# A change to a kernel

A Trainium2 kernel in raw Bass. Each change is traced through the code before it is run; then its result is given, and at the end why.

## The inputs

From the reference program:

~~~python
kernel_name = 'mk_vit_tower_d2_tok_img512_r4_66d335'
~~~

The reference program's inputs, by name, type and shape:

~~~text
x: float32 [8, 32, 32, 29]
L0_tok_W: float32 [29, 128]
L0_attn_Wq: float32 [128, 128]
L0_attn_bq: float32 [128]
L0_attn_Wk: float32 [128, 128]
L0_attn_bk: float32 [128]
L0_attn_Wv: float32 [128, 128]
L0_attn_bv: float32 [128]
L0_attn_Wo: float32 [128, 128]
L0_attn_bo: float32 [128]
L0_attn_gamma: float32 [128]
L0_attn_beta: float32 [128]
L0_ffn_attn_w: float32 [128, 1]
L0_ffn_attn_b: float32 [1]
L0_ffn_gate_w: float32 [128, 8]
L0_ffn_gate_b: float32 [8]
L0_ffn_w1: float32 [8, 128, 512]
L0_ffn_b1: float32 [8, 512]
L0_ffn_w2: float32 [8, 512, 128]
L0_ffn_b2: float32 [8, 128]
L1_attn_W_qkv: float32 [128, 384]
L1_attn_b_qkv: float32 [384]
L1_attn_W_proj: float32 [128, 128]
L1_attn_b_proj: float32 [128]
L1_ffn_Wr: float32 [128, 8]
L1_ffn_W1: float32 [8, 128, 512]
L1_ffn_b1: float32 [8, 512]
L1_ffn_W2: float32 [8, 512, 128]
L1_ffn_b2: float32 [8, 128]
~~~

## The kernel

This version passes the check below. Parts that the changes do not touch are left out, as marked.

~~~python
from contextlib import ExitStack
import concourse.bass as bass
from concourse import mybir
F32 = mybir.dt.float32
F32R = mybir.dt.float32r
BF16 = mybir.dt.bfloat16
I32 = mybir.dt.int32
U32 = mybir.dt.uint32
ALU = mybir.AluOpType
ACT = mybir.ActivationFunctionType
AX = mybir.AxisListType.X
P = 128
EPS = 1e-5
CH = 512
TPC = CH // P
ROW = P + 2
LIMIT = 60.0
class Tally:
    def __init__(self, start, parity=0):
        self.start, self.count, self.parity = start, 0, parity
    def next(self):
        self.count += 1
        return self.start + self.count
    def buffer(self):
        return (self.parity + self.count + 1) % 2
    def ends(self, count):
        assert self.count == count, (self.count, count)
class Core:
    def __init__(self, nc, ctx, tag):
        self.nc, self.ctx, self.tag = nc, ctx, tag
    def sb(self, name, shape, dt=F32):
        return self.ctx.enter_context(self.nc.sbuf_tensor(f"{self.tag}_{name}", shape, dt))
    def ps(self, name, shape):
        return self.ctx.enter_context(self.nc.psum_tensor(f"{self.tag}_{name}", shape, F32))
    def sem(self, name):
        return self.ctx.enter_context(self.nc.semaphore(f"{self.tag}_{name}"))
def split_f32r(nc, eng, hi, lo, src):
    nc.vector.tensor_copy(hi, src)
    eng.drain()
# ... lines 40 to 44 left out
def normalise(nc, dve, src, dst, stat, mv, veps, rs, var_done, rs_done, n, tiles=TPC):
# ... lines 46 to 51 left out
    nc.vector.tensor_scalar(veps[:, :], mv[:, :, 1], EPS, None, ALU.add).then_inc(var_done, 1)
    dve.wait_ge(rs_done, n)
    for i in range(tiles):
        last = nc.vector.tensor_scalar(dst(i), src(i), mv[:, i, 0:1], rs[:, i:i + 1], ALU.subtract, ALU.mult)
    return last
def moments(nc, dve, src, stat, mv, veps, var_done, tiles=TPC):
    for i in range(tiles):
        nc.vector.bn_stats(stat[:, i, :], src(i))
    dve.drain()
    for i in range(tiles):
        nc.vector.bn_aggr(mv[:, i, :], stat[:, i, :])
    dve.drain()
    nc.vector.tensor_scalar(veps[:, :], mv[:, :, 1], EPS, None, ALU.add).then_inc(var_done, 1)
def standardise(nc, src, dst, mv, rs, tiles=TPC):
# ... lines 66 to 71 stand in the diff
    KT = NH
    F = ins["xT"].shape[0]
    CPB = S // CH
    SCALE = float(DH) ** -0.5
# ... lines 76 to 82 stand in the diff
    UPP = 2 * KT
    BPP = UPP // 2
    assert T == NH == 8 and DH == 16 and CPB == 2
# ... lines 86 to 102 stand in the diff
        ks = [c.sb(f"ks{p}", [P, KT, HP * P], F32R) for p in range(2)]
        v = [c.sb(f"v{p}", [P, T, KT, 32]) for p in range(2)]
        n0 = [c.sb(f"n0{p}", [P, T, D]) for p in range(2)]
        xt = [c.sb(f"xt{p}", [F, S]) for p in range(2)]
# ... lines 107 to 121 left out
        most2, bound2, unsafe = c.sb("most2", [1, 2]), c.sb("bound2", [1, 1]), c.sb("unsafe", [1, 1], I32)
        parts = [c.sb(f"parts{p}", [D, 2, 2, HALF], F32R) for p in range(2)]
        stat_e, mv_e, veps_e, rs_e = c.sb("stat_e", [P, TPC, 6]), c.sb("mv_e", [P, TPC, 2]), c.sb("veps_e", [P, TPC]), c.sb("rs_e", [P, TPC])
        stat_f, mv_f, veps_f, rs_f = c.sb("stat_f", [P, TPC, 6]), c.sb("mv_f", [P, TPC, 2]), c.sb("veps_f", [P, TPC]), c.sb("rs_f", [P, TPC])
# ... lines 126 to 168 stand in the diff
        @block.sync
# ... lines 170 to 191 stand in the diff
            for i, n in enumerate(("Wq", "Wk", "Wv", "Wo")):
                sp.dma_start(w_raw[:, i, :], ins[n]).then_inc(w_in, 16)
            for i, n in enumerate(("bq", "bk")):
                sp.dma_start(bcol[:, i:i + 1], ins[n].rearrange("(d o) -> d o", o=1)).then_inc(w_in, 16)
            sp.dma_start(pieces_f[:, :], ins["pieces"]).then_inc(w_in, 16)
            for i, n in enumerate(("bv", "bo", "gamma", "beta", "attn_w")):
                sp.dma_start(brow[:, i, :], ins[n].rearrange("(o d) -> o d", o=1).broadcast_to([P, D])).then_inc(w_in, 16)
# ... lines 199 to 209 stand in the diff
                pool.wait_ge(var_e, b * CPB + (ch + 1))
                nc.gpsimd.tensor_tensor(rs_e[:, :], veps_e[:, :], half[:, 0:TPC], ALU.pow).then_inc(root_e, 1)
            def root_finish(b, half_, second):
                pool.wait_ge(var_f, b * 4 + (half_ * 2 + second + 1))
                nc.gpsimd.tensor_tensor(rs_f[:, :], veps_f[:, :], half[:, 0:TPC], ALU.pow).then_inc(root_f, 1)
            def embed_step(kind, ch, b):
                if kind == "E":
                    root_embed(b, ch)
                elif kind in ("q", "k"):
                    i = "qk".index(kind)
                    pool.wait_ge((qf_done, kf_done)[i], b * CPB + (ch + 1))
                    nc.gpsimd.tensor_tensor(sq[i][ch][:, :], qf[i][ch][:, :], qf[i][ch][:, :], ALU.mult).then_inc(sq_done, 1)
            def stream(b, half_):
                rows = [brow[:, i:i + 1, :].broadcast_to([P, TPC, D]) for i in (2, 3)]
                r = res[half_][:, :, :]
                tiles = bass.ds(b * T + half_ * TPC, TPC)
                pool.wait_ge(normal_done, b * 2 + (half_ + 1))
                nc.gpsimd.tensor_tensor(r, r, rows[0], ALU.mult)
                pool.drain()
                nc.gpsimd.tensor_tensor(r, r, rows[1], ALU.add)
                pool.drain()
                nc.gpsimd.tensor_tensor(H[:, tiles, :], H[:, tiles, :], r, ALU.add).then_inc(stream_done, 1)
            def finish(part, b, half_):
                if part == "add_bias":
                    root_finish(b, half_, 0)
                elif part == "normal":
                    stream(b, half_)
                elif part == "moments":
                    root_finish(b, half_, 1)
            def batch(b, par, prior, more):
                for m in range(BURSTS):
# ... lines 241 to 253 stand in the diff
                pool.drain()
                pool.sem_inc(cleared, 2)
# ... lines 256 to 266 stand in the diff
                for u in range(UNITS):
                    act.wait_ge(qk_done, b * UNITS + (u + 1))
                    act.wait_ge(pv_done, b * UNITS + (u + 1))
                    nc.scalar.activation(probs[u % NPR][:, :], psS[score_buffer(u)][:, :, :].rearrange("p a n -> p (a n)"),
                                         ACT.Exp).then_inc(exp_done, 1)
            act.sem_inc(kparts_out, 16)
            act.wait_ge(cleared, 2)
            for ch in range(CPB):
                redistribute(act, 0, 0, 1, ch)
            rounds(batch)
        @block.tensor
        def _(pe):
            def embed_step(kind, ch, b, par, ps):
                n = b * CPB + (ch + 1)
                if kind == "E":
                    pe.wait_ge(x_in[par], (b + (2 - par)) * 8)
# ... lines 283 to 285 left out
                    last.then_inc(emb_ps, 1)
# ... lines 287 to 291 left out
                elif kind in ("q", "k"):
                    pe.wait_ge(nt_done, n)
                    hi, lo, done = (wq_hi, wq_lo, q_ps) if kind == "q" else (wk_hi, wk_lo, k_ps)
                    product(nc, ps, hi[:, :], lo[:, :], nT_hi[ch][:, :], nT_lo[ch][:, :]).then_inc(done, 1)
# ... lines 296 to 305 left out
                    last.then_inc(v_ps, 1)
            def keys(b, par, h, kt, rows):
                hp, p = divmod(h, 2)
                return ks[par][64 * p:64 * p + rows, kt, hp * P:(hp + 1) * P]
# ... lines 310 to 316 stand in the diff
                        hp, p = divmod(h, 2)
                        rows, cols = slice(64 * p, 64 * p + KQ), slice(hp * P, (hp + 1) * P)
                        pe.wait_ge(pre_max, j * T + (b * (T * KT) + h + 1))
                        for a in range(2):
                            last = nc.tensor.matmul(psS[FREE[h % 2]][:, a, :], stage[rows, cols], ks[par][rows, 4 * a:4 * a + 4, cols],
                                                    start=True, stop=True)
                        last.then_inc(pre_qk, 1)
                pe.wait_ge(pre_max, (b + 1) * (T * KT) + 2)
                if read:
                    pe.wait_ge(psA_free, read)
                nc.tensor.transpose(psA[:, 0:P], negmax[:, :, :, :].rearrange("p q j h -> p (q j h)"), ident[:, :]).then_inc(gt_ps, 1)
                pe.wait_ge(gparts_done, b + 1)
            def rescue(b, par, read):
                pe.wait_ge(unsafe_done, b + 1)
                pe.sem_inc(waited, 1)
                with pe.If(pe.value_load(unsafe[0:1, 0:1], min_val=0, max_val=1)):
                    maximum(b, par, read)
# ... lines 334 to 342 stand in the diff
                    last = nc.tensor.matmul(psS[score_buffer(u)][:, p, :], ks[par][64 * p:64 * p + KG, kt, hp * P:(hp + 1) * P],
                                            queries(par, hp, p, a), start=True, stop=True)
                last.then_inc(qk_done, 1)
            def weigh(b, par, u):
                hp, rest = divmod(u, UPP)
                a, kt = divmod(rest, KT)
                if rest == 0:
                    pe.wait_ge(o_evac, b * HP + (hp + 1))
                for g in range(4):
                    p, cc = divmod(g, 2)
                    cols = p * CH + cc * HALF
# ... lines 354 to 371 stand in the diff
            def batch(b, par, prior, more):
                uses = psA_uses(b, prior)
                for m in range(BURSTS):
                    pe.wait_ge(exp_done, b * UNITS + (2 * m + 2))
                    if more and m == RESCUE:
                        rescue(b + 1, 1 - par, uses.next())
                        uses.count -= 1
# ... lines 379 to 394 stand in the diff
                if (kind, ch) == ("T", 0):
                    pe.wait_ge(wsplit, 1)
                if (kind, ch) == ("v", 0):
                    rescue(0, 0, 0)
                embed_step(kind, ch, 0, 0, FIRST_PS[kind, ch])
            pe.wait_ge(cleared, 2)
            for u in range(3):
# ... lines 402 to 411 stand in the diff
            dve.sem_inc(pre_qk, 1)
            dve.sem_inc(pre_max, 2)
            nc.vector.memset(worst[:, :, :], 0.0)
            nc.vector.memset(negmax[:, :, :, :], 0.0)
            def embed_read(kind, ch, b, par, ps, free):
                n = b * CPB + (ch + 1)
                dve.drain()
                if kind == "E":
                    dve.wait_ge(emb_ps, n)
                    read = nc.vector.tensor_tensor(H[:, bass.ds(b * T + ch * TPC, TPC), :], ps.rearrange("p (i d) -> p i d", d=D),
                                                   pe_tab[:, ch * TPC:(ch + 1) * TPC, :], ALU.add)
                elif kind == "T":
# ... lines 424 to 432 left out
                else:
                    dve.wait_ge(v_ps, n)
                    if b < 2 and ch == 0:
                        dve.wait_ge(cleared, (2, 4)[b])
                    read = nc.vector.tensor_tensor(v[par][:, ch * TPC:(ch + 1) * TPC, :, 0:DH], ps.rearrange("p (i j d) -> p i j d", j=KT, d=DH),
                                                   brow[:, 0:1, :].rearrange("p o (j d) -> p o j d", d=DH).broadcast_to([P, TPC, KT, DH]),
                                                   ALU.add)
                if free:
                    read.then_inc(psA_free, 1)
            def embed_rest(kind, ch, b, par):
                n = b * CPB + (ch + 1)
                if kind == "E":
                    dve.drain()
                    moments(nc, dve, lambda i: H[:, bass.ds(b * T + (ch * TPC + i), 1), :], stat_e, mv_e, veps_e, var_e)
                elif kind == "T":
                    dve.drain()
                    nc.vector.tensor_copy(nT_hi[ch][:, :], nT[ch][:, :])
                    dve.drain()
# ... lines 451 to 457 stand in the diff
                    nc.vector.tensor_copy(hi, src).then_inc((qf_done, kf_done)[i], 1)
                    dve.drain()
                    nc.vector.tensor_tensor(lo, src, hi.bitcast(F32), ALU.subtract).then_inc((qparts_done, kparts_done)[i], 1)
                elif kind == "N" and ch == CPB - 1:
# ... lines 462 to 476 left out
            def finish(part, b, half_):
                rows = [brow[:, i:i + 1, :].broadcast_to([P, TPC, D]) for i in range(5)]
                r = res[half_]
                tiles = bass.ds(b * T + half_ * TPC, TPC)
                dve.drain()
                if part == "add_bias":
                    nc.vector.tensor_tensor(r[:, :, :], r[:, :, :], rows[1], ALU.add)
                    dve.drain()
                    moments(nc, dve, lambda i: r[:, i, :], stat_f, mv_f, veps_f, var_f)
                elif part == "normal":
                    dve.wait_ge(root_f, b * 4 + (half_ * 2 + 1))
                    standardise(nc, lambda i: r[:, i, :], lambda i: r[:, i, :], mv_f, rs_f).then_inc(normal_done, 1)
                elif part == "moments":
                    dve.wait_ge(stream_done, b * 2 + (half_ + 1))
                    moments(nc, dve, lambda i: H[:, bass.ds(b * T + (half_ * TPC + i), 1), :], stat_f, mv_f, veps_f, var_f)
                    nc.vector.tensor_copy(mean1[:, tiles], mv_f[:, :, 0])
                elif part == "second":
                    dve.wait_ge(root_f, b * 4 + (half_ * 2 + 2))
                    standardise(nc, lambda i: H[:, bass.ds(b * T + (half_ * TPC + i), 1), :], lambda i: r[:, i:i + 1, :], mv_f, rs_f)
                    nc.vector.tensor_copy(rstd1[:, tiles], rs_f[:, :])
                elif part == "score":
                    nc.vector.tensor_tensor(r[:, :, :], r[:, :, :], rows[4], ALU.mult)
# ... lines 499 to 505 stand in the diff
                    for p in range(2):
                        rows = slice(64 * p, 64 * p + KQ)
                        nc.vector.tensor_copy(stage[rows, :].unsqueeze(1), qs[b % 2][rows, bass.ds(j, 1), :]).then_inc(staged, 1)
                    for h in range(T):
                        dve.wait_ge(pre_qk, j * T + (b * (T * KT) + h + 2))
                        dve.sem_inc(waited, 1)
                        nc.vector.tensor_reduce(negmax[:, h % 2, bass.ds(j, 1), h // 2], psS[FREE[h % 2]][:, :, :].rearrange("p a n -> p (a n)"),
                                                AX, ALU.max, negate=True).then_inc(pre_max, 1)
                dve.wait_ge(gt_ps, b + 1)
                nc.vector.tensor_copy(gf[:, :], psA[0:64, 0:P])
                dve.drain()
                nc.vector.tensor_copy(gparts[:, 0, :], gf[:, :])
                dve.drain()
                nc.vector.tensor_tensor(gparts[:, 1, :], gf[:, :], gparts[:, 0, :].bitcast(F32), ALU.subtract)
            def no_maximum():
                dve.sem_inc(pre_max, T * KT)
                dve.sem_inc(gt_ps, 1)
                dve.sem_inc(pre_qk, T * KT)
                dve.sem_inc(staged, 2 * KT)
                nc.vector.memset(gparts[:, :, :].bitcast(F32), 0.0)
# ... lines 526 to 532 stand in the diff
                    maximum(b)
                with dve.Else():
                    no_maximum()
                dve.drain()
# ... lines 537 to 557 stand in the diff
                nc.vector.tensor_tensor(res[t // TPC][:, t % TPC:t % TPC + 2, :], psA[:, 0:2 * P].rearrange("p (q d) -> p q d", q=2),
                                        n0[par][:, t:t + 2, :], ALU.add).then_inc(psA_free, 1)
            def batch(b, par, prior, more):
                for m in range(BURSTS):
                    q, r = divmod(m, BPP)
                    if r == BPP - 1:
# ... lines 564 to 585 stand in the diff
            embed_read("E", 0, 0, 0, FIRST_PS["E", 0], False)
            embed_rest("E", 0, 0, 0)
            embed_read("E", 1, 0, 0, FIRST_PS["E", 1], False)
# ... lines 589 to 596 left out
            dve.sem_inc(wsplit, 1)
# ... lines 598 to 602 left out
                embed_rest(kind, ch, 0, 0)
            dve.drain()
            dve.sem_inc(psA_free, 1)
# ... lines 606 to 615 stand in the diff
    nc.vector.tensor_tensor(more, theirs, mine, ALU.is_gt)
    nc.vector.tensor_tensor(same, theirs, mine, ALU.is_equal)
    dve.drain()
    nc.vector.tensor_tensor(same, same, lower.unsqueeze(1).broadcast_to(shape), ALU.mult)
    dve.drain()
    nc.vector.tensor_tensor(more, more, same, ALU.add)
    dve.drain()
    return nc.vector.tensor_reduce(out, more, AX, ALU.add)
# ... lines 624 to 645 left out
def expert_items(nc, c, block, items, ident, rows, raw1, raw2, rawb1, rawb2, out_func, rows_wait, rows_next, weigh,
# ... lines 647 to 660 left out
    hi_done, x_done, h_ps, g_done, lo_done, y_ps, y_done, t_read = (c.sem(n) for n in "hi_done x_done h_ps g_done lo_done y_ps y_done t_read".split())
# ... lines 662 to 665 left out
        def hidden(it, k, then=None):
# ... lines 667 to 697 left out
    def _(pe):
# ... lines 699 to 714 left out
        def second(it, k, n):
# ... lines 716 to 740 left out
        pe.sem_inc(y_ps, 2)
        pe.sem_inc(t_ps, 2)
# ... lines 743 to 750 left out
    def _(dve):
        def split_x(it, k):
            j, b = items.x_of(it, k), xb(it, k)
            dve.wait_ge(hi_done, j + 1)
            nc.vector.tensor_tensor(x_lo[b][:, :], psX[:, :], x_hi[b][:, :].bitcast(F32), ALU.subtract).then_inc(x_done, 1)
# ... lines 756 to 766 left out
        def low(it, k, n):
            m, i = it * R + k, k % 2
            dve.wait_ge(g_done, m * NB + (n + 1 + NB))
            nc.vector.tensor_tensor(g_lo[i][:, n, :], g[:, n, :], g_hi[i][:, n, :].bitcast(F32), ALU.subtract).then_inc(lo_done, 1)
        def body(it, k, does):
# ... lines 772 to 774 left out
            for n in range(NB):
                if does(1):
                    low(*items.at(it, k, 1), n)
                due, step, ahead = others[n]
                if due:
                    step(*items.at(it, k, ahead))
        dve.sem_inc(g_done, NB)
        dve.sem_inc(lo_done, NB)
        dve.sem_inc(y_done, 2)
        dve.sem_inc(t_read, 1)
# ... lines 785 to 797 left out
def sequence_gates(nc, H, mean1, rstd1, score1, gate, chosen, ins, B, S, D):
    E = ins["w1"].shape[0]
    T = S // P
    NT = B * T
    K = 2
    assert E == B == 8
    with ExitStack() as ctx:
# ... lines 805 to 809 left out
        spread = c.sb("spread", [P, NT, B])
# ... lines 811 to 823 left out
        tab_in, mx_done, pool_done, exp_done, gate_out, gate_in, pe_gate, dve_gate = (c.sem(n) for n in (
# ... lines 825 to 827 left out
        def _(sp):
            for dst, n in ((own[:, :, :], "own"), (lower[:, :, :], "lower"), (places[:, :, :, :], "places")):
                sp.dma_start(dst, ins[n]).then_inc(tab_in, 16)
            sp.dma_start(attn_b[:, :], ins["attn_b"].rearrange("(o d) -> o d", o=1).broadcast_to([P, 1])).then_inc(tab_in, 16)
            sp.dma_start(gate_w[:, :], ins["gate_w"]).then_inc(tab_in, 16)
            sp.dma_start(gate_b[:, :], ins["gate_b"].rearrange("(o d) -> o d", o=1).broadcast_to([B, E])).then_inc(tab_in, 16)
            sp.dma_start(ident_b[:, :], ins["ident"][0:B, 0:B]).then_inc(tab_in, 16)
# ... lines 835 to 838 left out
            sp.dma_start(gate[:, :, :], d_gate.rearrange("(o b) k -> o b k", o=1).broadcast_to([P, B, K])).then_inc(gate_in, 16)
# ... lines 840 to 846 left out
        def _(act):
            act.wait_ge(dve_gate, 1)
            nc.scalar.activation(e_sc[:, :, :], sc[:, :, :], ACT.Exp).then_inc(exp_done, 1)
            act.wait_ge(dve_gate, 6)
            nc.scalar.activation(pr[:, 0, :], lg[:, :], ACT.Exp, bias=nmx[:, :]).then_inc(exp_done, 1)
# ... lines 852 to 864 left out
        def _(dve):
# ... lines 866 to 871 left out
            nc.vector.tensor_tensor(sc[:, :, :], sc[:, :, :], mx_all[:, :].unsqueeze(2).broadcast_to([P, B, T]), ALU.subtract).then_inc(dve_gate, 1)
            dve.wait_ge(exp_done, 1)
            nc.vector.tensor_reduce(zs[:, :], e_sc[:, :, :], AX, ALU.add).then_inc(dve_gate, 1)
# ... lines 875 to 884 left out
            nc.vector.tensor_tensor(spread[:, :, :], own[:, :, :], e_sc[:, :, :].rearrange("p b t -> p (b t)").unsqueeze(2).broadcast_to([P, NT, B]),
                                    ALU.mult).then_inc(dve_gate, 1)
# ... lines 887 to 894 left out
            dve.wait_ge(exp_done, 2)
# ... lines 896 to 919 left out
            nc.vector.tensor_scalar(g2[:, :], g2[:, :], rsm[:, :], None, ALU.mult).then_inc(dve_gate, 1)
def sequence_experts(nc, H, ident, mean1, rstd1, gate, chosen, ins, B, S, D):
    E, _, HID = ins["w1"].shape
    NB = HID // P
    T = S // P
    CPB = S // CH
    K = 2
    assert NB == 4 and CPB == 2
    with ExitStack() as ctx:
# ... lines 929 to 934 left out
        step, f_done, x_ps, t_ps, w1_done, w2_done = (c.sem(n) for n in "step f_done x_ps t_ps w1_done w2_done".split())
        raw1_in, raw2_in = ([c.sem(f"{n}{r}") for r in range(K)] for n in ("raw1_in", "raw2_in"))
# ... lines 937 to 939 left out
        def _(sp):
# ... lines 941 to 951 left out
            with sp.Fori(0, B - 1) as b:
                for r in range(K):
                    for which, done in ((1, w1_done), (2, w2_done)):
                        sp.wait_ge(done, b * K + (r + 1))
                        sp.sem_inc(step, 1)
# ... lines 957 to 976 left out
        expert_items(nc, c, block, items, ident, lambda it, k: f, raw1, raw2, rawb1, rawb2, ACT.Gelu, rows_wait, rows_next, weigh,
                     raw1_in, raw2_in, w1_done, w2_done, x_ps, t_ps, NB, D)
def send_rows(pool, queue, rows, idx, k, T, sent):
    for t in range(T):
        pool.indirect_dma_start(queue, bass.IndirectOffsetOnAxis(ap=idx[:, k, t:t + 1], axis=0), rows[:, k, t, :], None).then_inc(sent, 16)
def block_attention(nc, H, queue, counts, row, idx, sent, ident, half, ins, B, S, D):
    SB = 32
    SG = P // SB
    T = S // P
    G = SB // SG
    E = ins["Wr"].shape[1]
    CPB = S // CH
    K = 2
# ... lines 990 to 993 left out
    with ExitStack() as ctx:
# ... lines 995 to 1003 left out
        before, all_ones = c.sb("before", [P, P]), c.sb("all_ones", [P, P])
# ... lines 1005 to 1013 left out
        same, left, pos, both = (c.sb(n, [P, T, E]) for n in ("same", "left", "pos", "both"))
# ... lines 1015 to 1020 left out
        psO = [c.ps(f"psO{i}", [P, CH]) for i in range(2)]
        psS, psR = c.ps("psS", [P, CH]), c.ps("psR", [P, CH])
        SC, TE = G * SB, T * E
        (w_in, cleared, ready, var_x, root_x, var_z, root_z, f_done, x_ps, hi_done, x_done, xt_done, qk_ps, qk_done, v_ps, v_done, s_ps,
         sub_done, exp_done, diag_done, o_ps, o_done, p_ps, h_done, zn_done, z_ps, z_done, l_ps, gap_done, ex_done, row_done, sel_done,
         pos_ps, slot_done) = (c.sem(n) for n in (
# ... lines 1027 to 1032 left out
        def _(sp):
            for dst, n in ((w_qk[:, :, :], "Wqk"), (w_v[:, :], "Wv1"), (w_proj[:, :], "Wproj"), (w_r[:, :], "Wr"),
                           (bcol[:, :], "b_qkv"), (rev[:, :, :], "rev"), (before[:, :], "before"), (base[:, :, :], "base"),
                           (place_of[:, :, :], "place_of")):
                sp.dma_start(dst, ins[n]).then_inc(w_in, 16)
            sp.dma_start(brow[:, :].rearrange("o (i d) -> o i d", d=D),
                         ins["b_proj"].rearrange("(o i d) -> o i d", o=1, i=1).broadcast_to([1, TPC, D])).then_inc(w_in, 16)
        @block.gpsimd
        def _(pool):
# ... lines 1042 to 1044 left out
            def send(n, lo, hi):
                pool.wait_ge(slot_done, n + 1)
                pool.wait_ge(row_done, n + 1)
                for i in range(lo, hi):
                    k, t = divmod(i, T)
                    pool.indirect_dma_start(queue, bass.IndirectOffsetOnAxis(ap=idx[n % NROW][:, k, t:t + 1], axis=0),
                                            row[n % NROW][:, k, t, :], None).then_inc(sent[n % NROW], 16)
# ... lines 1052 to 1070 left out
        def _(act):
# ... lines 1072 to 1091 left out
            def values(n):
                for h in range(2):
                    act.wait_ge(v_ps, n * 2 + (h + 1))
                    nc.scalar.activation(v[:, h * TPC:(h + 1) * TPC, :], psX[h][:, :].rearrange("p (i d) -> p i d", d=D), ACT.Copy).then_inc(v_done, 1)
# ... lines 1096 to 1142 left out
        def _(pe):
            def turn(n):
                pe.wait_ge(f_done, n + 1)
                for ch in range(CPB):
                    if n:
                        pe.wait_ge(v_done, (n - 1) * 2 + (ch + 1))
                    for i in range(TPC):
                        last = nc.tensor.transpose(psX[ch][:, i * P:(i + 1) * P], f[n % 2][:, ch * TPC + i, :], ident[:, :])
                    last.then_inc(x_ps, 1)
# ... lines 1152 to 1157 left out
            def project(n, ch):
                pe.wait_ge(x_done, n * CPB + (ch + 1))
                cols = slice(ch * CH, (ch + 1) * CH)
                for i in range(2):
                    if ch:
                        pe.wait_ge(qk_done, n * 4 + (i + 1))
                    product(nc, psQ[i][:, :], w_hi[:, i, :], w_lo[:, i, :], x_hi[:, cols], x_lo[:, cols]).then_inc(qk_ps, 1)
            def place(src, s):
                return src[:, s * SB:(s + 1) * SB]
            def values(n):
                pe.wait_ge(xt_done, n * CPB + CPB)
                for g in range(G):
                    last = nc.tensor.matmul(psX[g // TPC][:, g % TPC * D:(g % TPC + 1) * D], xT[:, g * P:(g + 1) * P], w_v[:, :], start=True, stop=True)
                    if g % TPC == TPC - 1:
                        last.then_inc(v_ps, 1)
# ... lines 1173 to 1243 left out
        def _(dve):
            def tile(n, i):
                return H[:, bass.ds(n * T + i, 1), :]
            def moments_of(n, norm, var):
                stat, mv, veps, _ = norm
# ... lines 1249 to 1268 left out
            def weights(b):
# ... lines 1270 to 1278 left out
                for a in range(SG):
                    rows = slice(a * SB, (a + 1) * SB)
                    last = nc.vector.transpose(diag[rows, :, rows], pr[rows, :, :])
                last.then_inc(diag_done, 1)
            def add(b):
# ... lines 1284 to 1361 left out
def plan_tiles(nc, queue, counts, row, idx, sent, tile_e, tile_row, ins, E, B, S, D):
    STRIDE = B * S + CH
    N = tile_e.shape[1]
    M = B * S // CH
    with ExitStack() as ctx:
# ... lines 1367 to 1370 left out
        tiles, ends = c.sb("tiles", [1, 1, E]), c.sb("ends", [1, 1, E])
        over, part = c.sb("over", [1, N, E]), c.sb("part", [1, N, E])
# ... lines 1373 to 1438 left out
def token_experts(nc, queue, result, tile_e, tile_row, ident, ins, B, S, D):
    E, _, HID = ins["W1"].shape
    NB = HID // P
    N = tile_e.shape[1]
    assert NB == 4 and N % 4 == 0
    with ExitStack() as ctx:
# ... lines 1445 to 1449 left out
        rows = [c.sb(f"rows{i}", [P, TPC, ROW]) for i in range(2)]
# ... lines 1451 to 1453 left out
        step, x_ps, t_ps, w1_done, w2_done, meta_done, out_ready, waited = (c.sem(n) for n in "step x_ps t_ps w1_done w2_done meta_done out_ready waited".split())
# ... lines 1455 to 1517 left out
def add_results(nc, H, result, out, B, S, D):
    T = S // P
    with ExitStack() as ctx:
# ... lines 1521 to 1523 left out
        both, summed, stored = c.sem("both"), c.sem("summed"), c.sem("stored")
        with nc.Block() as block:
            def load(eng, k):
                for b in range(B):
                    rows = result[k * B * S + b * S:k * B * S + (b + 1) * S, :]
# ... lines 1529 to 1550 left out
def tower(nc, ins, out):
    B, S, D, NH = 8, 1024, 128, 8
    nc.disable_value_cache = True
    with ExitStack() as ctx:
        c = Core(nc, ctx, "all")
        H = c.sb("H", [P, B * S // P, D])
        ident = c.sb("ident", [P, P])
# ... lines 1558 to 1572 left out
        E = ins["Wr"].shape[1]
        K = 2
        counts = c.sb("counts", [P, E])
        tiles = -(-(K * B * S // CH + E - 1) // 4) * 4
        tile_e, tile_row = c.sb("tile_e", [1, tiles], I32), c.sb("tile_row", [1, tiles], I32)
        queue = nc.dram_tensor("queue", [E * (B * S + CH) + CH, ROW], F32).ap()
        result = nc.dram_tensor("result", [K * B * S, D], F32).ap()
        row = [c.sb(f"row{p}", [P, K, S // P, ROW]) for p in range(3)]
# ... lines 1581 to 1586 left out
def host(inputs):
# ... lines 1588 to 1591 left out
    S, D = h * w, g["L0_tok_W"].shape[1]
# ... lines 1593 to 1602 left out
    E, B = 8, b
# ... lines 1604 to 1615 left out
    CH, K = 512, 2
    M, N = b * S // CH, -(-(K * b * S // CH + 7) // 4) * 4
# ... lines 1618 to 1624 left out
    T = S // 128
# ... lines 1626 to 1631 left out
def kernel(**inputs):
# ... lines 1633 to 1636 left out
    shape = inputs["x"].shape
    S, D = shape[1] * shape[2], inputs["L0_tok_W"].shape[1]
# ... lines 1639 to 1644 left out
~~~

## The check

Each version is built for the chip and then run in the instruction-level simulator with its race detector on. The run must end, and the outputs must be finite and agree with the reference within bounds. A version can fail by a data race, a semaphore race, a deadlock, NaN or inf, wrong values, a read of memory that it has not written, or a refusal by the build. The simulator fills memory that was never written with NaN and refuses most reads of bytes that still belong to an earlier tile.

## Change 1, to the kernel above

~~~diff
--- before.py
+++ after.py
@@ -66,6 +66,18 @@
     for i in range(tiles):
         last = nc.vector.tensor_scalar(dst(i), src(i), mv[:, i, 0:1], rs[:, i:i + 1], ALU.subtract, ALU.mult)
     return last
+def moments(nc, dve, src, stat, mv, veps, var_done, tiles=TPC):
+    for i in range(tiles):
+        nc.vector.bn_stats(stat[:, i, :], src(i))
+    dve.drain()
+    for i in range(tiles):
+        nc.vector.bn_aggr(mv[:, i, :], stat[:, i, :])
+    dve.drain()
+    nc.vector.tensor_scalar(veps[:, :], mv[:, :, 1], EPS, None, ALU.add).then_inc(var_done, 1)
+def standardise(nc, src, dst, mv, rs, tiles=TPC):
+    for i in range(tiles):
+        last = nc.vector.tensor_scalar(dst(i), src(i), mv[:, i, 0:1], rs[:, i:i + 1], ALU.subtract, ALU.mult)
+    return last
 def embed_and_attend(nc, H, ident, half, mean1, rstd1, score1, ins, B, S, D, NH):
     DH = D // NH
     T = S // P
@@ -76,7 +88,7 @@
     NPR, NSC = 4, 3
     HP = T // 2
     HALF = CH // 2
-    PIECES = ((0, 0, 0), (0, 1, 16), (1, 0, 32))
+    HIGH = (0, 1)
     KQ, KG = 48, 50
     UNITS = HP * 2 * KT
     BURSTS = UNITS // 2
@@ -86,17 +98,17 @@
     def score_buffer(u):
         u %= UNITS
         return u % NSC if u < 60 else (0, 1, 2, 1)[u - 60]
-    STEPS = {0: ("E", 0), 4: ("E", 1), 6: ("T", 0), 8: ("q", 0), 12: ("k", 0), 14: ("T", 1), 16: ("q", 1), 20: ("k", 1),
-             22: ("N", 0), 24: ("N", 1), 28: ("v", 0), 30: ("v", 1)}
+    STEPS = {1: ("E", 0), 3: ("E", 1), 5: ("T", 0), 7: ("q", 0), 9: ("k", 0), 11: ("T", 1), 13: ("q", 1), 15: ("k", 1),
+             17: ("N", 0), 19: ("N", 1), 27: ("v", 0), 29: ("v", 1)}
     FIRST = [("E", 0), ("E", 1), ("T", 0), ("q", 0), ("k", 0), ("T", 1), ("q", 1), ("k", 1), ("N", 0), ("N", 1), ("v", 0), ("v", 1)]
-    TURN, BACK, PROJECT = 1, 2, 3
-    RESCUE = 26
+    LATE = 2
+    RESCUE = 22
     FREE = (score_buffer(2 * RESCUE), score_buffer(2 * RESCUE + 1))
-    UPPER = {3: "add_bias", 7: "normal", 10: "moments", 11: "second", 13: "score"}
-    LOWER = {21: "add_bias", 23: "normal", 26: "moments", 27: "second", 29: "score"}
-    APPLY = {1: 0, 5: 1}
-    PSA_PAIR, PSA_EMBED = 3, len(STEPS)
-    PSA_BATCH = PSA_PAIR * HP + PSA_EMBED
+    UPPER = {2: ("moments", 0), 4: ("second", 0), 6: ("score", 0), 10: ("add_bias", 1), 12: ("normal", 1), 18: ("moments", 1), 23: ("second", 1),
+             25: ("score", 1)}
+    LOWER = {26: ("add_bias", 0), 28: ("normal", 0)}
+    APPLY = {2: 0, 8: 1}
+    PSA_BATCH = HP + len(STEPS)
     with ExitStack() as ctx:
         c = Core(nc, ctx, "a0")
         qs = [c.sb(f"qs{p}", [P, KT, HP * P], F32R) for p in range(2)]
@@ -126,43 +138,58 @@
         negmax = c.sb("negmax", [P, 4, KT, HP])
         gf = c.sb("gf", [64, P])
         gparts = c.sb("gparts", [64, 2, P], F32R)
-        o_sb = c.sb("o_sb", [P, CH])
+        o_t, o_n = c.sb("o_t", [P, CH // 32, 32]), c.sb("o_n", [P, CH])
+        rden, ctxT = c.sb("rden", [P, CH // 32]), c.sb("ctxT", [D, 2, P])
         stage = c.sb("stage", [P, HP * P], F32R)
-        rden = c.sb("rden", [P, 4, 4])
-        ctx_tm, ctxT = c.sb("ctx_tm", [P, 2, KT, DH]), c.sb("ctxT", [D, 2, P])
         res = [c.sb(f"res{p}", [P, TPC, D]) for p in range(2)]
         dq = [nc.dram_tensor(f"qparts{p}", [D, 2, 2, HALF], F32).ap() for p in range(2)]
         dk = [nc.dram_tensor(f"kparts{p}", [D, 2, 2, HALF], F32).ap() for p in range(2)]
+        dctx = [nc.dram_tensor(f"contexts{i}", [D, 2, P], F32).ap() for i in range(2)]
         psS = [c.ps(f"psS{p}", [P, 2, CH]) for p in range(NSC)]
         psO, psA = c.ps("psO", [P, CH]), c.ps("psA", [P, CH])
         (tok_in, pe_in, w_in, wsplit, x_in0, x_in1, emb_ps, var_e, root_e, var_f, root_f, n0_done, nt_ps, nt_done, q_ps, k_ps, v_ps,
-         psA_free, cleared, normal_done, stream_done, qparts_done, kparts_done, qparts_out, kparts_out, stack_in, pre_qk, pre_max, gt_ps,
-         gparts_done, guard_in, qk_done, exp_done, pv_done, o_evac, ht_ps, ctx_done, ct_ps, ctxT_done, staged,
+         psA_free, cleared, normal_done, stream_done, qparts_done, kparts_done, qparts_out, kparts_out, pre_qk, pre_max, gt_ps,
+         gparts_done, guard_in, qk_done, exp_done, pv_done, o_evac, norm_done, ctx_out, ctx_in, staged,
          op_done, sq_done, n_ps, waited, qf_done, kf_done, unsafe_done) = (c.sem(n) for n in (
             "tok_in pe_in w_in wsplit x_in0 x_in1 emb_ps var_e root_e var_f root_f n0_done nt_ps nt_done q_ps k_ps v_ps "
-            "psA_free cleared normal_done stream_done qparts_done kparts_done qparts_out kparts_out stack_in pre_qk pre_max gt_ps "
-            "gparts_done guard_in qk_done exp_done pv_done o_evac ht_ps ctx_done ct_ps ctxT_done staged "
+            "psA_free cleared normal_done stream_done qparts_done kparts_done qparts_out kparts_out pre_qk pre_max gt_ps "
+            "gparts_done guard_in qk_done exp_done pv_done o_evac norm_done ctx_out ctx_in staged "
             "op_done sq_done n_ps waited qf_done kf_done unsafe_done").split())
         x_in = (x_in0, x_in1)
+        stack_in = [[c.sem(f"stack_in{p}{ch}") for ch in range(CPB)] for p in range(2)]
         N_W = 12
-        STACK = 16 * 2 * 2 * len(PIECES) * CPB
+        STACK = 16 * 2 * 2 * 2
         GUARD = 16 * 4
         def rounds(batch):
             for b in range(B):
                 batch(b, b % 2, b > 0, b + 1 < B)
-        def redistribute(eng, b, par, kind, ch):
+        def store_parts(eng, b, kind, ch):
             done, out, dram = ((qparts_done, qparts_out, dq), (kparts_done, kparts_out, dk))[kind]
             eng.wait_ge(done, b * CPB + ch + 1)
             eng.dma_start(dram[ch], parts[kind][:, :, :, :].bitcast(F32)).then_inc(out, 16)
+        def load_parts(eng, b, par, kind, ch):
+            out, dram = ((qparts_out, dq), (kparts_out, dk))[kind]
             eng.wait_ge(out, (b * CPB + ch) * 16 + 32)
-            src = dram[ch].rearrange("(j d) a p t -> d j a p t", d=DH)
+            both = dram[ch].rearrange("(j d) a p t -> p (d a) j t", d=DH)
+            high = dram[ch].rearrange("(j d) a p t -> p d a j t", d=DH)[:, :, HIGH[kind], :, :]
             for p in range(2):
-                for piece in PIECES:
-                    rows = slice(64 * p + piece[2], 64 * p + piece[2] + DH)
-                    eng.dma_start((qs, ks)[kind][par][rows, :, ch * HALF:(ch + 1) * HALF].bitcast(F32),
-                                  src[:, :, piece[kind], p, :]).then_inc(stack_in, 16)
+                for row, src in ((0, both[p]), (2 * DH, high[p])):
+                    rows = slice(64 * p + row, 64 * p + row + src.shape[0])
+                    eng.dma_start((qs, ks)[kind][par][rows, :, ch * HALF:(ch + 1) * HALF].bitcast(F32), src).then_inc(stack_in[par][ch], 16)
+        def redistribute(eng, b, par, kind, ch):
+            store_parts(eng, b, kind, ch)
+            load_parts(eng, b, par, kind, ch)
+        def send_guard(eng, b, par):
+            eng.wait_ge(gparts_done, b + 1)
+            for p in range(2):
+                for i in range(2):
+                    row = 64 * p + KQ + i
+                    eng.dma_start(qs[par][row:row + 1, :, :].bitcast(F32).rearrange("o j (h t) -> o (j h) t", t=P),
+                                 gparts[32 * p:32 * p + 32, i, :].bitcast(F32)).then_inc(guard_in, 16)
+        def wait_guard(eng, b):
+            eng.wait_ge(guard_in, (b + 1) * GUARD)
         def psA_uses(b, prior):
-            return Tally(b * PSA_BATCH - PSA_PAIR) if prior else Tally(0)
+            return Tally(b * PSA_BATCH - LATE) if prior else Tally(0)
         FIRST_BANKS = [psA[:, :], psO[:, :]] + [psS[i][:, a, :] for i in range(NSC) for a in range(2)] + [psS[0][:, 0, :], psS[0][:, 1, :], psO[:, :], psA[:, :]]
         FIRST_PS = {step: FIRST_BANKS[i] for i, step in enumerate(FIRST)}
         block = ctx.enter_context(nc.Block())
@@ -170,22 +197,29 @@
         def _(sp):
             def load_x(b, par):
                 sp.dma_start(xt[par][:, :], ins["xT"][:, bass.ds(b * S, S)]).then_inc(x_in[par], 16)
-            def send_guard(b, par):
-                sp.wait_ge(gparts_done, b + 1)
+            def spread(pair):
+                sp.wait_ge(norm_done, pair + 1)
                 for p in range(2):
-                    for i in range(2):
-                        row = 64 * p + KQ + i
-                        sp.dma_start(qs[par][row:row + 1, :, :].bitcast(F32).rearrange("o j (h t) -> o (j h) t", t=P),
-                                     gparts[32 * p:32 * p + 32, i, :].bitcast(F32)).then_inc(guard_in, 16)
+                    for cc in range(2):
+                        row = 64 * p + 32 * cc
+                        sp.dma_start(dctx[pair % 2][64 * cc:64 * cc + 64, p, :].rearrange("(i d) t -> d i t", d=DH),
+                                     o_n[row:row + DH, :].rearrange("d (i t) -> d i t", t=P)).then_inc(ctx_out, 16)
+                sp.wait_ge(ctx_out, (pair + 1) * 4 * 16)
+                if pair:
+                    sp.wait_ge(op_done, pair)
+                sp.dma_start(ctxT[:, :, :], dctx[pair % 2]).then_inc(ctx_in, 16)
             def batch(b, par, prior, more):
-                if more:
-                    if b + 2 < B:
-                        sp.wait_ge(emb_ps, (b + 1) * CPB)
-                        load_x(b + 2, par)
-                    for ch in range(CPB):
-                        for kind in range(2):
-                            redistribute(sp, b + 1, 1 - par, kind, ch)
-                    send_guard(b + 1, 1 - par)
+                if prior:
+                    spread(b * HP - 1)
+                if b + 2 < B:
+                    sp.wait_ge(emb_ps, (b + 1) * CPB)
+                    load_x(b + 2, par)
+                for q in range(CPB):
+                    if more:
+                        redistribute(sp, b + 1, 1 - par, 0, q)
+                        redistribute(sp, b + 1, 1 - par, 1, q)
+                    spread(b * HP + q)
+                spread(b * HP + 2)
             sp.dma_start(w_tok[:, :], ins["Wtok"]).then_inc(tok_in, 16)
             load_x(0, 0)
             sp.dma_start(pe_tab[:, :, :], ins["pe"].rearrange("(t p) d -> p t d", p=P)).then_inc(pe_in, 16)
@@ -199,11 +233,11 @@
             load_x(1, 1)
             sp.sem_inc(qparts_out, 16)
             sp.wait_ge(cleared, 2)
-            for ch in range(CPB):
-                redistribute(sp, 0, 0, 0, ch)
-            send_guard(0, 0)
+            redistribute(sp, 0, 0, 0, 0)
+            redistribute(sp, 0, 0, 0, 1)
             sp.wait_ge(cleared, 4)
             rounds(batch)
+            spread(B * HP - 1)
         @block.gpsimd
         def _(pool):
             def root_embed(b, ch):
@@ -241,13 +275,15 @@
                     if more and m in STEPS:
                         embed_step(*STEPS[m], b + 1)
                     if prior and m in UPPER:
-                        finish(UPPER[m], b - 1, 1)
+                        part, half_ = UPPER[m]
+                        finish(part, b - 1, half_)
                     if m in LOWER:
-                        finish(LOWER[m], b, 0)
+                        part, half_ = LOWER[m]
+                        finish(part, b, half_)
+                    if more and m == RESCUE - 1:
+                        send_guard(pool, b + 1, 1 - par)
             def clear(par):
-                nc.gpsimd.memset(v[par][:, :, :, :], 0.0)
-                pool.drain()
-                nc.gpsimd.memset(v[par][:, :, :, DH:DH + 1], 1.0)
+                nc.gpsimd.memset(v[par][:, :, :, DH:], 1.0)
                 for q in range(2):
                     pool.drain()
                     nc.gpsimd.memset(ks[par][64 * q + 32:64 * q + 64, :, :].bitcast(F32), 1.0)
@@ -256,11 +292,12 @@
             clear(0)
             for kind, ch in FIRST:
                 embed_step(kind, ch, 0)
+            send_guard(pool, 0, 0)
             pool.drain()
             clear(1)
             rounds(batch)
-            for part in UPPER.values():
-                finish(part, B - 1, 1)
+            for part, half_ in UPPER.values():
+                finish(part, B - 1, half_)
         @block.scalar
         def _(act):
             def batch(b, par, prior, more):
@@ -310,7 +347,8 @@
             def queries(par, hp, p, a):
                 return qs[par][64 * p:64 * p + KG, :, hp * P:(hp + 1) * P].rearrange("k (c a i) t -> k c a i t", c=2, a=2)[:, :, a, :, :]
             def maximum(b, par, read):
-                pe.wait_ge(stack_in, (b + 1) * STACK)
+                for ch in range(CPB):
+                    pe.wait_ge(stack_in[b % 2][ch], (b // 2 + 1) * STACK)
                 with pe.Fori(0, KT) as j:
                     pe.wait_ge(staged, j * 2 + (b * 2 * KT + 2))
                     for h in range(T):
@@ -334,9 +372,10 @@
             def scores(b, par, u):
                 if u >= UNITS:
                     b, par, u = b + 1, 1 - par, u - UNITS
+                if u % (UNITS // CPB) == 0:
+                    pe.wait_ge(stack_in[par][u // (UNITS // CPB)], (b // 2 + 1) * STACK)
                 if u == 0:
-                    pe.wait_ge(stack_in, (b + 1) * STACK)
-                    pe.wait_ge(guard_in, (b + 1) * GUARD)
+                    wait_guard(pe, b)
                 hp, rest = divmod(u, UPP)
                 a, kt = divmod(rest, KT)
                 for p in range(2):
@@ -354,18 +393,8 @@
                     last = nc.tensor.matmul(psO[32 * g:32 * g + 32, a * HALF:(a + 1) * HALF], v[par][:, 2 * hp + p, kt, :],
                                             probs[u % NPR][:, cols:cols + HALF], start=(kt == 0), stop=(kt == KT - 1))
                 last.then_inc(pv_done, 1)
-            def turn(pair):
-                pe.wait_ge(o_evac, pair + 2)
-                for i in range(4):
-                    last = nc.tensor.transpose(psA[:, i * P:(i + 1) * P], o_sb[:, i * P:(i + 1) * P], ident[:, :])
-                last.then_inc(ht_ps, 1)
-            def turn_back(pair):
-                pe.wait_ge(ctx_done, pair + 1)
-                for p in range(2):
-                    last = nc.tensor.transpose(psA[:, p * P:(p + 1) * P], ctx_tm[:, p, :, :].rearrange("p j d -> p (j d)"), ident[:, :])
-                last.then_inc(ct_ps, 1)
             def project(pair):
-                pe.wait_ge(ctxT_done, pair + 1)
+                pe.wait_ge(ctx_in, (pair + 1) * 16)
                 for p in range(2):
                     last = nc.tensor.matmul(psA[:, p * P:(p + 1) * P], ctxT[:, p, :], w_raw[:, 3, :], start=True, stop=True)
                 last.then_inc(op_done, 1)
@@ -379,16 +408,16 @@
                     for u in (2 * m + 3, 2 * m + 4):
                         if u < UNITS or more:
                             scores(b, par, u)
+                    q, r = divmod(m, BPP)
+                    pair = b * HP + (q - LATE)
+                    if r == 0 and pair >= 0:
+                        pe.wait_ge(psA_free, uses.next())
+                        project(pair)
                     for u in (2 * m, 2 * m + 1):
                         weigh(b, par, u)
-                    q, r = divmod(m, BPP)
-                    pair = b * HP + (q - 1)
                     if more and m in STEPS:
                         pe.wait_ge(psA_free, uses.next())
                         embed_step(*STEPS[m], b + 1, 1 - par, psA[:, :])
-                    if r in (TURN, BACK, PROJECT) and (q or prior):
-                        pe.wait_ge(psA_free, uses.next())
-                        {TURN: turn, BACK: turn_back, PROJECT: project}[r](pair)
             pe.sem_inc(pv_done, NPR)
             pe.wait_ge(tok_in, 16)
             for kind, ch in FIRST:
@@ -402,10 +431,10 @@
                 scores(0, 0, u)
             pe.wait_ge(psA_free, 1)
             rounds(batch)
-            uses = Tally((B - 1) * PSA_BATCH - PSA_PAIR + PSA_PAIR * HP)
-            for step in (turn, turn_back, project):
+            uses = Tally((B - 1) * PSA_BATCH - LATE + HP)
+            for pair in range(B * HP - LATE, B * HP):
                 pe.wait_ge(psA_free, uses.next())
-                step(B * HP - 1)
+                project(pair)
         @block.vector
         def _(dve):
             dve.sem_inc(o_evac, 1)
@@ -451,7 +480,7 @@
                     nc.vector.tensor_tensor(nT_lo[ch][:, :], nT[ch][:, :], nT_hi[ch][:, :].bitcast(F32), ALU.subtract).then_inc(nt_done, 1)
                 elif kind in ("q", "k"):
                     i = "qk".index(kind)
-                    hi, lo = (parts[i][:, a, :, :].rearrange("d p (l t) -> d l p t", t=P) for a in range(2))
+                    hi, lo = (parts[i][:, a, :, :].rearrange("d p (l t) -> d l p t", t=P) for a in (HIGH[i], 1 - HIGH[i]))
                     src = qf[i][ch][:, :].rearrange("d (l p t) -> d l p t", p=2, t=P)
                     dve.drain()
                     dve.wait_ge((qparts_out, kparts_out)[i], n * 16)
@@ -499,7 +528,8 @@
                     dve.drain()
                     nc.vector.tensor_reduce(score1[:, tiles], r[:, :, :], AX, ALU.add)
             def maximum(b):
-                dve.wait_ge(stack_in, (b + 1) * STACK)
+                for ch in range(CPB):
+                    dve.wait_ge(stack_in[b % 2][ch], (b // 2 + 1) * STACK)
                 with dve.Fori(0, KT) as j:
                     dve.wait_ge(pre_qk, j * T + (b * (T * KT) + 1))
                     dve.sem_inc(waited, 1)
@@ -526,7 +556,7 @@
             def guard(b):
                 dve.drain()
                 if b:
-                    dve.wait_ge(guard_in, b * GUARD)
+                    wait_guard(dve, b - 1)
                 dve.wait_ge(unsafe_done, b + 1)
                 dve.sem_inc(waited, 1)
                 with dve.If(dve.value_load(unsafe[0:1, 0:1], min_val=0, max_val=1)):
@@ -537,21 +567,16 @@
                 dve.sem_inc(gparts_done, 1)
             def out_of_psum(b, hp):
                 dve.wait_ge(pv_done, b * UNITS + ((hp + 1) * UPP + NPR))
-                nc.vector.tensor_copy(o_sb[:, :], psO[:, :]).then_inc(o_evac, 1)
+                nc.vector.transpose(o_t[:, :, :].rearrange("p k e -> p (k e)"), psO[:, :]).then_inc(o_evac, 1)
             def divide(pair):
-                dve.wait_ge(ht_ps, pair + 1)
-                o = psA[:, :].rearrange("p (i g e) -> p i g e", i=4, e=32)
-                nc.vector.reciprocal(rden[:, :, :].unsqueeze(3), o[:, :, :, DH:DH + 1])
-                dve.drain()
-                nc.vector.tensor_tensor(ctx_tm[:, :, :, :].rearrange("p q (c i) d -> p i (q c) d", c=2), o[:, :, :, 0:DH],
-                                        rden[:, :, :].unsqueeze(3).broadcast_to([P, 4, 4, DH]), ALU.mult).then_inc(psA_free, 1)
-                dve.drain()
-                dve.sem_inc(ctx_done, 1)
-            def evacuate(pair):
-                dve.wait_ge(ct_ps, pair + 1)
-                nc.vector.tensor_copy(ctxT[:, :, :], psA[:, 0:2 * P].rearrange("p (q t) -> p q t", q=2)).then_inc(psA_free, 1)
-                dve.drain()
-                dve.sem_inc(ctxT_done, 1)
+                dve.drain()
+                nc.vector.reciprocal(rden[:, :].unsqueeze(2), o_t[:, :, DH:DH + 1])
+                dve.drain()
+                nc.vector.tensor_tensor(o_t[:, :, 0:DH], o_t[:, :, 0:DH], rden[:, :].unsqueeze(2).broadcast_to([P, CH // 32, DH]), ALU.mult)
+                dve.drain()
+                if pair:
+                    dve.wait_ge(ctx_out, pair * 4 * 16)
+                nc.vector.transpose(o_n[:, :], o_t[:, :, :].rearrange("p k e -> p (k e)")).then_inc(norm_done, 1)
             def add_input(pair, par, hp):
                 dve.wait_ge(op_done, pair + 1)
                 t = 2 * hp
@@ -564,22 +589,20 @@
                         out_of_psum(b, q)
                     if more and m in STEPS:
                         embed_read(*STEPS[m], b + 1, 1 - par, psA[:, :], True)
-                    if q or prior:
-                        pair, hp = b * HP + (q - 1), (q - 1) % HP
-                        if r == TURN:
-                            divide(pair)
-                        elif r == BACK:
-                            evacuate(pair)
-                        elif r == PROJECT:
-                            add_input(pair, par if q else 1 - par, hp)
+                    if r == 0 and (q >= LATE or prior):
+                        add_input(b * HP + (q - LATE), par if q >= LATE else 1 - par, (q - LATE) % HP)
+                    if r == 0 and (q or prior):
+                        divide(b * HP + (q - 1))
                     if more and m in STEPS:
                         embed_rest(*STEPS[m], b + 1, 1 - par)
                     if more and m in APPLY:
                         embed_apply(APPLY[m], b + 1, 1 - par)
                     if prior and m in UPPER:
-                        finish(UPPER[m], b - 1, 1)
+                        part, half_ = UPPER[m]
+                        finish(part, b - 1, half_)
                     if m in LOWER:
-                        finish(LOWER[m], b, 0)
+                        part, half_ = LOWER[m]
+                        finish(part, b, half_)
                     if more and m == RESCUE - 1:
                         guard(b + 1)
             dve.wait_ge(pe_in, 16)
@@ -606,10 +629,11 @@
             rounds(batch)
             out = B * HP - 1
             divide(out)
-            evacuate(out)
-            add_input(out, (B - 1) % 2, HP - 1)
-            for part in UPPER.values():
-                finish(part, B - 1, 1)
+            for part, half_ in UPPER.values():
+                if (part, half_) == ("add_bias", 1):
+                    for pair in range(B * HP - LATE, B * HP):
+                        add_input(pair, (B - 1) % 2, pair % HP)
+                finish(part, B - 1, half_)
 def rank(nc, dve, out, more, same, p, lower):
     shape = list(more.shape)
     mine, theirs = p.unsqueeze(3).broadcast_to(shape), p.unsqueeze(2).broadcast_to(shape)
~~~

### Trace

1. Hunks in order.
 - `moments` and `standardise` are defined again with the printed bodies.
 - `PIECES` becomes `HIGH = (0, 1)`; `STEPS`, `RESCUE` (22), `UPPER`, `LOWER`, `APPLY`, `LATE = 2` and `PSA_BATCH = 16` change.
 - `o_t`, `o_n` and DRAM `dctx` replace `o_sb` and `ctx_tm`.
 - `stack_in` becomes four semaphores; `norm_done`, `ctx_out`, `ctx_in` are new; `ht_ps`, `ctx_done`, `ct_ps`, `ctxT_done` go.
 - Redistribution is split and uses two pieces. `send_guard` moves to gpsimd. SP gains `spread`.
 - `clear` writes 1.0 to `v[..., DH:]`.
 - PE loses `turn` and `turn_back`; `project` moves before `weigh`.
 - DVE: `out_of_psum` and `divide` use 32x32 transposes, and `add_input` comes two pairs late.

2. Constants: UNITS 64, BURSTS 32, UPP 16, BPP 8, HP 4, HALF 256.

3. Stack rows. `both[p]` is [32, 8, 256] with row 2d+a; the strides 1024 (d) and 512 (a) merge. Row 32+d holds `HIGH[kind]`. For q, a=0 is hi; for k, `(HIGH[i], 1 - HIGH[i])` puts hi at a=1. Products are q_hi·k_lo at even rows, q_lo·k_hi at odd rows and q_hi·k_hi at rows 32 to 47, the three needed terms. Rows 48 and 49 remain the guard against ones. Each `stack_in[par][ch]` gets 2 kinds × 2 p × 2 rows × 16 = 128 = STACK per batch, and `(b // 2 + 1) * STACK` matches. The ch halves hold hp 0,1 and hp 2,3, so the wait at u=32 is where hp=2 begins.

4. Context layout. psO[32g+e, a·256+i·128+t], g=2p+cc. The Trainium skill's Vector engine page says the DVE transposes 32x32 blocks independently, so o_t[32g+r, k, e] = psO[32g+e, 32k+r]. `DH:DH + 1` is the denominator, because v column 16 is 1.0. The second transpose restores o_n[32g+d, column]. `spread` takes row 64p+32cc, 16 rows, 4 blocks of 128, into dctx rows 64cc+16i+d: j=4cc+2a+i, as `(c a i)` orders queries. The old layout is reproduced. Columns 16 to 31 of o_t are sums written by the first transpose, so the second reads no unwritten bytes. v columns 0 to 15 come from `embed_read` before `weigh`. The PSUM source and SBUF destination are fp32, which the engine reads and writes.

5. psA count. Batch 0: projects at m=16 and 24, plus 12 embeds, is 14 uses; with the initial increment psA_free reaches 15. Batch 1 starts at `Tally(16 - 2)`, next 15. Batch 7 starts at 110 and makes 4 uses; the tail starts at 112-2+4=114, waits 115 for pair 30 and 116 for pair 31. `add_input(30)` supplies 116. Embed bursts are all odd and projects are at multiples of 8, so PE and DVE use psA in the same order.

6. Deadlock through `spread`? Batch b, m=0: DVE `add_input(4b-2)` needs project(4b-2), whose spread ended the previous SP batch. `divide(4b-1)` then raises norm_done; SP spreads 4b-1 once op_done reaches 4b-1. At m=8 project(4b-1) follows. spread(4b) stands behind the ch-0 redistribution, whose parts come at m=7 and 9, and is needed at m=16. spread(4b+1) stands behind ch 1, parts at m=13 and 15, needed at m=24. Each need is later than its supply. In the tail, spread(31) waits op_done 31, given by project(30). No cycle appears.

7. Buffers in `spread`. o_n: `divide` waits ctx_out for all earlier pairs before its last transpose. dctx[pair%2]: its last reader was the ctxT load of pair-2; SP waited op_done pair-1, and project(pair-2) had waited ctx_in. ctxT: the same op_done wait protects it. Increments of ctx_out for a pair need norm_done after DVE's wait, so no foreign increment can meet it.

8. res and n0. res[0] is read up to `score` at m=6 and rewritten at m=16; res[1] is read up to m=25 and rewritten at the next m=0. n0 tiles 6,7 of batch b-1 are read by `add_input` at m=8, before `embed_apply(1)` in that burst; n0 is double-buffered. The body of `embed_apply` is left out. mv_f and rs_f pass through add_bias 0, moments 0, add_bias 1, moments 1 without overlap, and root_f values 4b+1 to 4b+4 follow that order. In the tail `add_input` precedes add_bias 1.

9. Rescue. At m=22 exp_done covers units 44 and 45, in buffers 2 and 0; unit 46 is in buffer 1. FREE is (2, 0). In the prologue psS[0] last held N0 and N1. The body that forms `unsafe` is left out; the bound it tests follows those norms and PE waits `unsafe_done`. Pool's `send_guard` at m=21 waits on DVE's `guard` of that burst, which needs Pool's squares from m≤15, already issued. In the prologue `send_guard(pool, 0, 0)` follows `clear(0)`, so v0's wait for cleared 2 is met; clear(1) follows it, and v0 of batch 1 waits for 4.

10. Does the split stack wait lose an order on dq? `dq[ch]` is indexed by ch only. The load of (b, q, 1) reads dq[1]; the store of (b+1, q, 1) writes it. Formerly PE waited for the whole stack at u=0. Now ch 1 is waited at u=32, issued at m=14 (2m+4=32), while `("q", 1)` is embedded at m=13. The PE chain therefore no longer orders this store. For k, m=15 follows m=14, which closes k; ch 0 is closed at u=0.

11. Follow q further. All q loads and stores are on the SP queue, in order. Between them SP issues the store of (b+1, q, 0) and waits for it: `eng.wait_ge(out, (b * CPB + ch) * 16 + 32)`. That store spans 128 rows, so it runs on 16 engines. The skill's DMA page says the completion increment is a strongly ordered write landing only after every earlier write of that SDMA engine. All sixteen increments thus imply the older load has written, hence read. On the chip the order holds. A detector that counts only a DMA's own semaphore would see a gap here, and this remains the chief doubt.

12. o_t and rden reuse: bursts between `divide` and the next `out_of_psum` contain a `dve.drain()` (m=2, 10, 18, 26 through `finish`, or an embed step in batch 0). `divide` itself drains before each dependent read. Space grows by about 1 KiB per partition; the full sum cannot be formed from the printed lines.

13. Weighing: values, counts and progress close. The riskiest access is the store into dq[1] against the previous batch's load, closed by SP's wait on `qparts_out` for the 16-engine store issued between them. The forecast is a pass, with a data race at dq[1] as the likeliest alternative.

Verdict before the run: it passes the check (chance of passing: 64 in 100).

### Result

The version passed the check. It also gave the right result on a Trainium2 chip.

## Why change 1 passed

A near version failed with a semaphore race:

~~~text
SemaphoreRace: SP (I-132) increments semaphore 127:a0_stack_in1 from 128 to 144 and is not ordered after PE (I-2818)'s wait for it >= 128, which can be met by Activation (I-896) (incremented it to 80), Activation (I-897) (incremented it to 96), Activation (I-898) (incremented it to 112), Activation (I-899) (incremented it to 128) and also by Activation (I-897) (incremented it to 96), Activation (I-898) (incremented it to 112), Activation (I-899) (incremented it to 128) and this update: on hardware the wait may pass after either.
~~~

From that version to this one (the hunks that bear on the fault; 4 others are left out):

~~~diff
--- before.py
+++ after.py
@@ -145,16 +145,17 @@
         dq = [nc.dram_tensor(f"qparts{p}", [D, 2, 2, HALF], F32).ap() for p in range(2)]
         dk = [nc.dram_tensor(f"kparts{p}", [D, 2, 2, HALF], F32).ap() for p in range(2)]
-        dctx = nc.dram_tensor("contexts", [D, 2, P], F32).ap()
+        dctx = [nc.dram_tensor(f"contexts{i}", [D, 2, P], F32).ap() for i in range(2)]
         psS = [c.ps(f"psS{p}", [P, 2, CH]) for p in range(NSC)]
         psO, psA = c.ps("psO", [P, CH]), c.ps("psA", [P, CH])
         (tok_in, pe_in, w_in, wsplit, x_in0, x_in1, emb_ps, var_e, root_e, var_f, root_f, n0_done, nt_ps, nt_done, q_ps, k_ps, v_ps,
-         psA_free, cleared, normal_done, stream_done, qparts_done, kparts_done, qparts_out, kparts_out, stack_in0, stack_in1, pre_qk, pre_max, gt_ps,
+         psA_free, cleared, normal_done, stream_done, qparts_done, kparts_done, qparts_out, kparts_out, pre_qk, pre_max, gt_ps,
          gparts_done, guard_in, qk_done, exp_done, pv_done, o_evac, norm_done, ctx_out, ctx_in, staged,
          op_done, sq_done, n_ps, waited, qf_done, kf_done, unsafe_done) = (c.sem(n) for n in (
             "tok_in pe_in w_in wsplit x_in0 x_in1 emb_ps var_e root_e var_f root_f n0_done nt_ps nt_done q_ps k_ps v_ps "
-            "psA_free cleared normal_done stream_done qparts_done kparts_done qparts_out kparts_out stack_in0 stack_in1 pre_qk pre_max gt_ps "
+            "psA_free cleared normal_done stream_done qparts_done kparts_done qparts_out kparts_out pre_qk pre_max gt_ps "
             "gparts_done guard_in qk_done exp_done pv_done o_evac norm_done ctx_out ctx_in staged "
             "op_done sq_done n_ps waited qf_done kf_done unsafe_done").split())
-        x_in, stack_in = (x_in0, x_in1), (stack_in0, stack_in1)
+        x_in = (x_in0, x_in1)
+        stack_in = [[c.sem(f"stack_in{p}{ch}") for ch in range(CPB)] for p in range(2)]
         N_W = 12
         STACK = 16 * 2 * 2 * 2
@@ -175,5 +176,5 @@
                 for row, src in ((0, both[p]), (2 * DH, high[p])):
                     rows = slice(64 * p + row, 64 * p + row + src.shape[0])
-                    eng.dma_start((qs, ks)[kind][par][rows, :, ch * HALF:(ch + 1) * HALF].bitcast(F32), src).then_inc(stack_in[ch], 16)
+                    eng.dma_start((qs, ks)[kind][par][rows, :, ch * HALF:(ch + 1) * HALF].bitcast(F32), src).then_inc(stack_in[par][ch], 16)
         def redistribute(eng, b, par, kind, ch):
             store_parts(eng, b, kind, ch)
@@ -373,5 +374,5 @@
                     b, par, u = b + 1, 1 - par, u - UNITS
                 if u % (UNITS // CPB) == 0:
-                    pe.wait_ge(stack_in[u // (UNITS // CPB)], (b + 1) * STACK)
+                    pe.wait_ge(stack_in[par][u // (UNITS // CPB)], (b // 2 + 1) * STACK)
                 if u == 0:
                     wait_guard(pe, b)
~~~

The weak place is PE's late wait for the second stack half. `scores` waits for ch 1 at u=32, which is issued at m=14 (2m+4 = 32). The next batch's `("q", 1)` is embedded at m=13, so SP may start loading its ch-1 stack before PE has passed that wait.

The near version had one `stack_in[ch]` for all batches. Its message shows the effect on `a0_stack_in1`: PE waits for 128, and SP's I-132 lifts the count from 128 to 144. Four loads before Activation's four give 64. I-897, I-898, I-899 and I-132 give 64 more, so the wait could pass without I-896. I-132 is likely batch 1's first ch-1 q load.

`then_inc(stack_in[par][ch], 16)` sends batch b+1 to the other parity, and the wait becomes `(b // 2 + 1) * STACK`. The next user of the same semaphore is batch b+2. Its q parts need a PE product at m=13 of batch b+1, after PE's u=32 wait in batch b. No later increment can then meet that wait.

The message gives the deciding rule. The DMA page states the same hazard for two DMAs in flight on one semaphore. The near version on a chip: not run. The older kernel waited for the whole stack at u=0, before the next batch's embeds.

The trace in hindsight. The forecast was right. Step 10 decided most: it found that m=13 precedes the u=32 wait at m=14. It applied this only to the bytes of `dq[1]`, though. Step 3 checked that 128 equals STACK and never asked whether the next batch's increments could meet the wait, so the parity index that prevents the near version's race was not credited.

Steps 8 and 9 rested partly on the left-out bodies of `embed_apply` and of the code that forms `unsafe`. The pass settles that the checker raised nothing on `dq[1]`. Step 11's argument that the intervening 16-engine store orders the load is not separately proved by the chip's right result.

To carry over. When a wait for DMA loads is split and moved later, check whether the next batch's loads can increment the same semaphore before that wait passes. If they can, find the line that gives them another semaphore or orders them after the wait or after the increments that the wait counts.
